# A change to a kernel

A Trainium2 kernel in raw Bass. Each change is traced through the code before it is run; then its result is given, and at the end why.

## The inputs

From the reference program:

~~~python
kernel_name = 'mk_gnn_ffn_d2_gnn_r16_f707b8'
~~~

The reference program's inputs, by name, type and shape:

~~~text
x: float32 [3125, 256]
src: int32 [100000]
dst: int32 [100000]
edge_attr_64: float32 [100000, 64]
L0_gnn_W1: float32 [320, 512]
L0_gnn_b1: float32 [512]
L0_gnn_W2: float32 [512, 256]
L0_gnn_b2: float32 [256]
L0_ffn_gate_w: float32 [256, 16]
L0_ffn_gate_b: float32 [16]
L0_ffn_w1: float32 [16, 256, 512]
L0_ffn_w2: float32 [16, 256, 512]
L0_ffn_w3: float32 [16, 512, 256]
L1_gnn_W: float32 [256, 256]
L1_gnn_b: float32 [256]
L1_ffn_attention_mask: float32 [8, 1, 1, 256]
L1_ffn_wr: float32 [256, 1]
L1_ffn_br: float32 [1]
L1_ffn_w1: float32 [256, 1024]
L1_ffn_b1: float32 [1024]
L1_ffn_w2: float32 [1024, 256]
L1_ffn_b2: float32 [256]
~~~

## The kernel

This version passes the check below. Parts that the changes do not touch are left out, as marked.

~~~python
from contextlib import ExitStack
import concourse.bass as bass
from concourse import mybir
ALU = mybir.AluOpType
ACT = mybir.ActivationFunctionType
AX = mybir.AxisListType
F32 = mybir.dt.float32
BF16 = mybir.dt.bfloat16
F16 = mybir.dt.float16
I32 = mybir.dt.int32
U32 = mybir.dt.uint32
N = 3125
NT = 25
D = 256
NE = 100000
E0 = 782
# ... lines 17 to 28 stand in the diff
LASTROW = (NE - GE) // 8
PADS = NG * GE - NE
# ... lines 31 to 34 left out
NX = 16
HID = 512
NS = 64
# ... lines 38 to 44 left out
LANE0 = (0, 22, 43)
RG = 4
# ... lines 47 to 59 stand in the diff
NSY = 3
NYV = 8
GROUPS3 = [[0]] + [list(range(a, a + 4)) for a in range(1, NR, 4)]
IN3 = [gi for gi, g in enumerate(GROUPS3) for _ in g]
NGR = len(GROUPS)
PORDER = list(range(NGR - 2)) + [NGR - 1, NGR - 2]
PLAST = 4 * NGR - 2
PASSES = [list(range(0, 12)), list(range(12, 20)), list(range(20, 25))]
# ... lines 68 to 70 left out
SETS = [[[0, 1, 2, 3], [4, 5, 6, 7], [8, 9, 10, 11]], [[12, 13, 14, 15], [16, 17, 18, 19]], [[20, 21, 22], [23, 24]]]
ALL_SETS = [g for p in SETS for g in p]
# ... lines 73 to 80 stand in the diff
RS3 = RS2 + len(COMB)
(V_CST, V_DF, V_NM0, V_IDX, V_YIDX, V_SHIFT0, V_COLS, V_M, V_SLOT, V_SLOT1, V_SLOT2, V_EI, V_IDS, V_DEG, V_DINV, V_LOOP, V_TWO, V_RID, V_RID1, V_RID2, V_RID3,
# ... lines 83 to 85 left out
class Cut:
    def __init__(self, arena, at=0):
        self.arena, self.at = arena, at
    def __call__(self, shape, dt=F32):
        n = 1
        for s in shape:
            n *= s
        words = n if dt not in (BF16, F16) else (n + 1) // 2
        assert self.at + words <= HB, (self.at, words)
        v = self.arena[:, self.at:self.at + words]
        self.at += words
        if dt in (BF16, F16):
            v = v.bitcast(dt)[:, 0:n]
        elif dt != F32:
            v = v.bitcast(dt)
        if len(shape) == 2:
            v = v.rearrange("p (a b) -> p a b", b=shape[1])
        elif len(shape) == 3:
            v = v.rearrange("p (a b c) -> p a b c", b=shape[1], c=shape[2])
        return v
class Lane:
    def __init__(self, e):
        self.e, self.got, self.n, self.at = e, {}, {}, None
    def wait_ge(self, sem, val):
        if val > self.got.get(sem.name, 0):
            self.e.wait_ge(sem, val)
            self.got[sem.name] = val
    def done(self, ins, sem):
        ins.then_inc(sem, 1)
        self.n[sem.name] = self.n.get(sem.name, 0) + 1
        self.at = (sem, self.n[sem.name])
        return self.at
    def hold(self):
        if self.at:
            self.wait_ge(*self.at)
def bc(ap, axis, n):
    v = ap.unsqueeze(axis)
    shape = list(v.shape)
    shape[axis] = n
    return v.broadcast_to(shape)
# ... lines 126 to 129 left out
def y_rows(k):
    return min(KR * (k + 1), NT * 128)
def y_groups(k):
    return next(g + 1 for g, tiles in enumerate(COMB) if 128 * (tiles[-1] + 1) >= y_rows(k))
def columns_by(g):
# ... lines 135 to 142 stand in the diff
    with ctx:
        def sb(name, shape, dt=F32):
            return ctx.enter_context(nc.sbuf_tensor(name, shape, dt))
        def sem(name):
            return ctx.enter_context(nc.semaphore(name))
        def sems(name, n):
            return [sem(f"{name}{i}") for i in range(n)]
        PS = [ctx.enter_context(nc.psum_tensor(f"ps{i}", [128, 512], F32)) for i in range(8)]
        X = sb("X", [128, NT, D])
        XB = sb("XB", [128, NT, D])
        ident = sb("ident", [128, 128])
# ... lines 154 to 176 left out
        CB = sb("CB", [128, SLP], BF16)
        BB = sb("BB", [128, SLP], BF16)
# ... lines 179 to 191 left out
        iob2 = sb("iob2", [128, 128, 2], BF16)
# ... lines 193 to 201 left out
        ones16 = sb("ones16", [128, 128], F16)
        padt = sb("padt", [1, 128], I32)
        gf = sb("gf", [128, 1], I32)
        gst = sb("gst", [128, 1])
        cf = sb("cf", [128, 8], I32)
        cst = sb("cst", [128, 8])
# ... lines 208 to 218 stand in the diff
        late = sb("late", [128, NR])
        slo = sb("slo", [128, EC], BF16)
        shi = sb("shi", [128, EC], BF16)
        cn = sb("cn", [128, NT])
        ei = sb("ei", [128, NS], I32)
        newx = sb("newx", [128, NS], I32)
        tok_out = sb("tok_out", [128, NS], U32)
# ... lines 226 to 232 stand in the diff
        dc_d = nc.dram_tensor("dc_scr", [CH * 128], I32).ap()
        sc_d = nc.dram_tensor("sc_scr", [CH * 128], I32).ap()
        cnt_d = nc.dram_tensor("cnt_scr", [SLP], F32).ap()
# ... lines 236 to 242 stand in the diff
        sel = ca([NQ])
        h128 = ca([NQ])
        assert ca.at <= D + 3 * EC + NT * 256
        ca = Cut(arena, D + 3 * EC + NT * 256)
# ... lines 247 to 250 left out
        sp2 = ca([KR])
# ... lines 252 to 261 left out
        ringf = ring.rearrange("p a (r f) -> p a r f", f=64)
# ... lines 263 to 274 stand in the diff
        Bf = Sg.bitcast(F32)
        ca = Cut(arena, 10240)
        cWn = ca([2, D])
        weights_at = ca.at
        CT = ca([2, 512])
# ... lines 280 to 292 left out
        ca = Cut(arena, mlp_end)
        idb = ca([NT, 2], BF16)
        M = ca([NX, NT, 2], BF16)
        inc = ca([NX, NT])
        place = ca([NX, NT, 2])
        full = ca([NX], I32)
# ... lines 299 to 311 stand in the diff
        yb = ca([4, D])
        ca2 = Cut(arena, ca.at)
        W3 = Cut(arena, 3072)([NW, 4, D])
        ca = Cut(arena)
# ... lines 316 to 321 left out
        mov = Cut(arena, 3072 + NT * 128)([NT * 2, 64, 2], BF16)
        ca3 = Cut(arena, 3072 + NT * 256)
        ids1, ids2, ids3 = ca3([NS]), ca3([NS]), ca3([NS])
        assert ca3.at <= 10240
# ... lines 326 to 339 stand in the diff
        gr = Cut(arena, ca.at)([RG * 2, 512])
        assert ca.at + RG * 2 * 512 <= HB - NAB * ABW // 2
        AT = ca([3, 2, 512])
        identY = ca([128])
# ... lines 344 to 347 left out
        ca = Cut(arena)
# ... lines 349 to 372 left out
        gid = ca([NR], U32)
# ... lines 374 to 380 stand in the diff
        ld_ring = sems("ld_ring", RA)
        st_A = sems("st_A", NEV)
        st_y = sems("st_y", NSY)
        ld_yv = sems("ld_yv", NYV)
        st_xt = sem("st_xt")
# ... lines 386 to 389 left out
        ld_ab = sems("ld_ab", NAB)
# ... lines 391 to 396 stand in the diff
            "xn", "yh", "set", "xh3", "xt3", "h3"))
        (v_own, v_once, v_pad, v_goff, v_cmp, v_drel, v_r1, v_oh, v_lo, v_agg, v_hp, v_ohl, v_x1, v_ag1, v_nm1, v_lg, v_ex,
         v_hid, v_yb, v_onehot, v_c2, v_ag2, v_nm2, v_yl, v_set, v_x3, v_ag3, v_nm3, v_res, v_cnt3,
         v_y) = (sem("v_" + n) for n in (
# ... lines 401 to 403 left out
        (p_once, p_drel, p_seg, p_part, p_deg, p_xt, p_tp, p_hid, p_out, p_gt, p_gm, p_xT, p_h1, p_h2, p_y,
         p_cols, p_adj, p_k, p_conv, p_tot, p_xt3, p_h3, p_y3) = (sem("p_" + n) for n in (
            "once", "drel", "seg", "part", "deg", "xt", "tp", "hid", "out", "gt", "gm", "xT", "h1", "h2", "y",
            "cols", "adj", "k", "conv", "tot", "xt3", "h3", "y3"))
        def sync_program(eng):
# ... lines 409 to 411 left out
            eng.dma_start(Di[96:NG - 1, :], row(dst[96 * GE:cut0])).then_inc(ld_D, 16)
            eng.dma_start(Di[NG - 1:NG, PADS:GE], row(dst[cut0:NE])).then_inc(ld_D, 16)
# ... lines 414 to 416 left out
            e.wait_ge(g_iota, 1)
            eng.dma_start(Di[NG - 1:NG, 0:PADS], neg1[:, :]).then_inc(ld_D, 16)
            e.wait_ge(v_goff, 1)
            cut1 = (CH - 1) * 128
            for k in range(NQ):
                e.wait_ge(p_seg, k - RA + 1)
# ... lines 423 to 431 left out
                if k in (20, 22):
# ... lines 433 to 436 left out
                    e.wait_ge(g_iota, 7)
# ... lines 438 to 446 left out
                if k == 17:
                    eng.dma_start(b2g[:, :], row(gb2).broadcast_to([128, D])).then_inc(ld_w0, 16)
                if k == 18:
                    eng.dma_start(gw[:, :, :], gate_w.rearrange("(k p) n -> p k n", p=128)).then_inc(ld_w0, 16)
                if k == 19:
                    eng.dma_start(gb[:, :], row(gate_b).broadcast_to([128, NX])).then_inc(ld_w0, 16)
                if k == 21:
                    e.wait_ge(a_once, A_CNT)
                    eng.dma_start(row(cnt_d), counts[0:1, :]).then_inc(st_cnt, 16)
                if k == 24:
# ... lines 457 to 463 stand in the diff
                    for a, b in ((0, 112), (112, 127)):
                        eng.dma_start(srci[a:b, 0:E0], src[a * E0:b * E0].rearrange("(p c) -> p c", c=E0)).then_inc(ld_src, 16)
                    eng.dma_start(srci[127:128, 0:EL], src[127 * E0:NE].rearrange("(p c) -> p c", c=EL)).then_inc(ld_src, 16)
                if k == 30:
                    eng.dma_start(cbr[:, :], row(cb).broadcast_to([128, D])).then_inc(ld_w1, 16)
                    eng.dma_start(wrr[:, :], wr.rearrange("d o -> o d").broadcast_to([128, D])).then_inc(ld_w1, 16)
                if k == 32:
                    eng.dma_start(brr[:, :], br.rearrange("(a n) -> a n", a=1).broadcast_to([128, 1])).then_inc(ld_w1, 16)
                    eng.dma_start(fb1c[:, :], fb1.rearrange("(c p) -> p c", p=128), allow_slow_non_contiguous=True).then_inc(ld_w1, 16)
                    eng.dma_start(fb2r[:, :], row(fb2).broadcast_to([128, D])).then_inc(ld_w1, 16)
                if k == 40:
                    e.wait_ge(g_iota, G_SEG)
                    for j in range(2):
                        eng.dma_start(y2_d[j * NT * 128 + N:(j + 1) * NT * 128, :], azf[0:NT * 128 - N, 0:D]).then_inc(st_zero, 16)
            e.wait_ge(v_agg, NGR)
            eng.dma_start(cWn, cW.rearrange("(k p) n -> p k n", p=128)).then_inc(ld_cw, 16)
            for g in GROUPS:
                a, b = g[0], g[-1] + 1
                e.wait_ge(a_xh1, b)
                eng.dma_start(xt_d[a * 128:b * 128, :].rearrange("(t p) d -> p t d", p=128), XB[:, a:b, :]).then_inc(st_xt, 16)
            def expert_weights(i):
                s, m = i % NW, lane_slot(i)
                e.wait_ge(v_once, V_EI)
                e.wait_ge(v_once, V_SLOT)
# ... lines 488 to 498 left out
                e.wait_ge(p_once, P_IDS)
                fresh = eng.value_load(newx[0:1, m:m + 1], min_val=0, max_val=1)
                with eng.If(fresh):
                    r = eng.value_load(ei[0:1, m:m + 1], min_val=0, max_val=NX - 1)
                    eng.dma_start(W3[:, s, :, :], ev3[:, bass.ds(r * 4, 4), :]).then_inc(ld_e3[s], 16)
                with eng.Else():
                    eng.sem_inc(ld_e3[s], 16)
# ... lines 506 to 526 stand in the diff
            while 2 * (m + 1) <= G0:
                adjacency_out(m)
                m += 1
            for i in range(NS + 1):
# ... lines 531 to 533 left out
                if i and i - 1 + NW < NS:
                    expert_weights(i - 1 + NW)
# ... lines 536 to 542 stand in the diff
                a, b = COMB[g][0], COMB[g][-1] + 1
                for i in range(4):
# ... lines 545 to 551 stand in the diff
                    eng.dma_start(gr[:, 2 * (g % RG):2 * (g % RG) + b - a, j * D:(j + 1) * D],
# ... lines 553 to 577 left out
        def pool_program(eng):
            e = Lane(eng)
            def iota(ap, pattern, sem_, base=0, cm=0):
                eng.iota(ap, pattern=pattern, base=base, channel_multiplier=cm,
                         allow_small_or_imprecise_dtypes=True).then_inc(sem_, 1)
# ... lines 583 to 602 stand in the diff
            iota(io16[:, :], [[1, NX]], g_iota)
            iota(io25[:, :], [[128, NT]], g_iota)
            iota(iob25[:, :], [[1, NT]], g_iota)
            iota(iob2[:, :, :], [[1, 128], [0, 2]], g_iota)
            iota(io64[:, :], [[128, NS]], g_iota)
            iota(iop1[:, :], [[0, 1]], g_iota, base=1, cm=1)
            iota(iotk[:, :, :], [[1, NT], [NT, 2]], g_iota)
            eng.memset(notfirst[:, :, 1:NT], 1.0).then_inc(g_iota, 1)
            eng.memset(notfirst[:, :, 0:1], 0.0).then_inc(g_iota, 1)
# ... lines 612 to 617 stand in the diff
                e.wait_ge(st_xt, 16 * NGR)
# ... lines 619 to 631 left out
            for k in range(KT):
                for g in range(y_groups(k)):
# ... lines 634 to 640 stand in the diff
                a, b = g[0], g[-1] + 1
                e.wait_ge(v_res, b)
                eng.dma_start(xh_d[a * 128:b * 128, :].rearrange("(t p) d -> p t d", p=128), XB[:, a:b, :]).then_inc(st_x3, 16)
# ... lines 644 to 652 left out
            def pull(r, into, frm, sem_):
                e.wait_ge(v_once, V_GID)
                e.wait_ge(st_x3, 16 * 2 * NP_)
                e.wait_ge(p_k, KT * len(PASSES))
# ... lines 657 to 662 left out
            def result(r):
                e.wait_ge(v_y, r + 1)
                e.wait_ge(v_once, V_SID)
# ... lines 666 to 690 left out
        def scalar_program(eng):
# ... lines 692 to 695 left out
            def x_turned(t):
                e.wait_ge(p_xt, t + 1)
                eng.activation(XB[:, t, :], PS[7][:, 0:256], ACT.Identity).then_inc(a_xt, 1)
            def parts_out(*units):
                for u in units:
                    g, bank = PORDER[u // 4], 6 if u == PLAST + 1 else u % 4
                    e.wait_ge(p_part, units[-1] + 1)
                    e.wait_ge(a_xt, GROUPS[g][-1] + 1)
                    eng.activation(part_of(g, u % 4), PS[bank][:, 0:128 * len(GROUPS[g])], ACT.Identity).then_inc(a_part, 1)
            e.wait_ge(v_goff, 2)
# ... lines 706 to 713 stand in the diff
                for u in range(PLAST):
# ... lines 715 to 717 left out
                e.wait_ge(p_seg, m + 1)
# ... lines 719 to 722 left out
                eng.activation(agg[:, bass.ds(window, 1), :].rearrange("p a b -> p (a b)"), PS[4 + m % 3][:, 0:65],
                               ACT.Identity).then_inc(a_seg, 1)
# ... lines 725 to 729 left out
                for t in range(2 * (m - SQ_AT), min(2 * (m - SQ_AT) + 2, NT)):
                    if t >= 0:
                        e.wait_ge(v_once, V_NM0)
# ... lines 733 to 735 left out
                if m == SQ_AT + 13:
                    e.wait_ge(a_sq, NT)
                    eng.activation(rs[:, :], mv[:, :, 1], ACT.Sqrt, bias=epsc[:, 0:1], scale=1.0 / D).then_inc(a_rs, 1)
                if XT_AT - 1 <= m < XT_AT - 1 + NT:
                    e.wait_ge(v_once, V_SHIFT0)
                    normalize(m - XT_AT + 1, a_xh0)
            def turned(gi):
                if gi < NGR:
# ... lines 744 to 747 left out
                    eng.activation(CT[0:64, gi % 2, 0:n], PS[7][0:64, 0:n], ACT.Identity).then_inc(a_ct, 1)
            def gate_in(gi, c):
                if 0 <= gi < NGR:
# ... lines 751 to 754 left out
                    eng.activation(XT1[:, c, 0:n], PS[c][:, 0:n], ACT.Identity).then_inc(a_xt1, 1)
# ... lines 756 to 783 left out
            eng.dma_start(f1, fw1.rearrange("(k p) n -> p k n", p=128)).then_inc(ld_f, 16)
# ... lines 785 to 794 stand in the diff
                e.wait_ge(p_xT, i + 1)
                e.wait_ge(p_h2, i - 1)
                eng.activation(xT[:, i % 2, :], PS[4][:, 0:256], ACT.Identity).then_inc(a_xT, 1)
            def adjacency(first, end):
                for h in range(2 * first, 2 * end):
                    m = h // 4
# ... lines 801 to 808 stand in the diff
            for i in range(NS):
                if i + 1 < NS:
# ... lines 811 to 816 left out
            e.wait_ge(v_once, V_DEG)
            eng.activation(dinv[:, :], dinv[:, :], ACT.Sqrt).then_inc(a_once, 1)
            for gi, g in enumerate(COMB):
# ... lines 820 to 824 left out
                for t in g:
                    normalize(t, a_xn)
                    e.wait_ge(a_xn, t + 1)
                    e.wait_ge(p_y, NS)
                    e.wait_ge(p_h2, NS)
                    eng.activation(yhl[:, t, 0:256], XB[:, t, :], ACT.Identity, scale=YS).then_inc(a_yh, 1)
            q = 0
            for n in range(len(PASSES)):
                e.wait_ge(p_k, KT * (n + 1))
                for g in SETS[n]:
# ... lines 835 to 841 stand in the diff
                    e.wait_ge(v_ag3, b)
# ... lines 843 to 847 left out
            def selected_turned(gi):
                n = 128 * len(GROUPS3[gi])
                for c in range(2):
                    e.wait_ge(p_xt3, 2 * gi + c + 1)
                    e.wait_ge(p_h3, 8 * (gi - 1))
                    e.wait_ge(p_k, KT * len(PASSES))
                    eng.activation(XT3[:, gi % 2, c, 0:n], PS[c][:, 0:n], ACT.Identity).then_inc(a_xt3, 1)
# ... lines 855 to 865 left out
        def vector_program(eng):
            e = Lane(eng)
            def own(ins):
                e.done(ins, v_own)
# ... lines 870 to 888 left out
            e.wait_ge(g_iota, 5)
# ... lines 890 to 904 left out
            e.wait_ge(p_once, P_STA)
            own(eng.tensor_scalar(tmp, PS[7][:, 0:NQ], -1.0, None, ALU.add))
            e.hold()
            e.done(eng.tensor_scalar(goff, tmp, 128.0, float(LASTROW), ALU.mult, ALU.min), v_goff)
            e.done(eng.tensor_scalar(sel[0:NG, :], tmp[0:NG, :], iop[0:NG, 0:1], None, ALU.is_equal), v_once)
            own(eng.tensor_tensor(hq, ioq, tmp, ALU.subtract))
            e.hold()
# ... lines 912 to 927 stand in the diff
                e.wait_ge(g_iota, G_SEG)
                e.wait_ge(ld_cnt, 32)
# ... lines 930 to 941 stand in the diff
                if half == 0:
                    e.wait_ge(ld_src, 48)
                    own(eng.tensor_scalar(s1, srci, 7, None, ALU.logical_shift_right))
# ... lines 945 to 949 left out
            def rest_one(k):
# ... lines 951 to 953 left out
                e.wait_ge(p_seg, k - DB + 2)
# ... lines 955 to 963 left out
            e.wait_ge(g_iota, 8)
            e.wait_ge(v_drel, 2)
            for k in range(0, NQ, 2):
# ... lines 967 to 969 left out
                e.wait_ge(p_seg, k - DB + 2)
# ... lines 971 to 1011 left out
            for gi in range(NGR + 2):
# ... lines 1013 to 1044 left out
                        own(eng.max_index(mi[:, t, :], mx[:, t, :], lg[:, t, :]))
                if gi in (1, 2):
# ... lines 1047 to 1062 stand in the diff
            e.hold()
            own(eng.scalar_tensor_tensor(idb[:, NT - 1, :], bc(padc[:, 0], 1, 2), 100.0, idb[:, NT - 1, :], ALU.mult, ALU.add))
            e.hold()
            e.done(eng.tensor_tensor(M, bc(iob2[:, 0:NX, :], 2, NT), bc(idb, 1, NX), ALU.is_equal), v_once)
            e.done(eng.tensor_tensor(two_e[:, :, :], mx[:, :, 0:2], bc(mx[:, :, 0], 2, 2), ALU.subtract), v_ex)
            e.wait_ge(p_once, P_POS)
# ... lines 1069 to 1115 left out
            e.wait_ge(p_once, P_IDS)
# ... lines 1117 to 1124 left out
            e.done(eng.tensor_scalar(tok_in[:, :], ids3, -1.0, 0.0, ALU.add, ALU.max), v_once)
            own(eng.tensor_scalar(ids2, ids1, 0.0, 100000.0, ALU.is_equal, ALU.mult))
# ... lines 1127 to 1142 stand in the diff
                if c < NCS:
# ... lines 1144 to 1241 left out
            for n in range(len(PASSES)):
                e.wait_ge(p_k, KT * (n + 1))
                for g in SETS[n]:
# ... lines 1245 to 1251 stand in the diff
                        conv_weights(q - 1)
# ... lines 1253 to 1265 left out
            e.wait_ge(g_iota, G_ALL)
# ... lines 1267 to 1309 left out
            e.wait_ge(p_once, P_TWO)
# ... lines 1311 to 1344 left out
            e.wait_ge(p_once, P_RID)
# ... lines 1346 to 1353 left out
            for gi, g in enumerate(GROUPS3):
# ... lines 1355 to 1361 left out
                for r in g:
# ... lines 1363 to 1365 left out
                    e.wait_ge(ld_xs[gi], 16 * (NS // 4 + len(g)))
# ... lines 1367 to 1369 left out
        def tensor_program(eng):
            e = Lane(eng)
            e.wait_ge(v_cmp, 1)
            eng.matmul(PS[7][:, 0:NQ], ones[0:NG, :], cmpg[0:NG, :], start=True, stop=True).then_inc(p_once, 1)
            e.wait_ge(v_once, V_DF)
            for hf in range(2):
                for r in range(4):
                    ins = eng.matmul(PS[4 + hf][:, r * NQ:(r + 1) * NQ], Dr[:, 4 * hf + r, :], sel[0:NG, :], start=True, stop=True)
# ... lines 1378 to 1385 stand in the diff
            for k in range(3):
                chunks_of_slots(k)
            def x_turned(t):
# ... lines 1389 to 1392 left out
                eng.transpose(PS[7][:, 128:256], XB[:, t, 128:256], ident[:, :]).then_inc(p_xt, 1)
            def x_part(h):
                u, i = h // 2, h % 2
                g, c = GROUPS[PORDER[u // 4]], u % 4
                bank = 6 if u == PLAST + 1 else c
                e.wait_ge(v_once, V_YIDX)
# ... lines 1399 to 1405 left out
            for m in range(NQ):
# ... lines 1407 to 1420 left out
                ins.then_inc(p_seg, 1)
                if m % 2 and 3 <= m < 13:
                    chunks_of_slots(m // 2 + 2)
                if m == 29:
# ... lines 1425 to 1431 stand in the diff
                    if m == part_slot(h):
                        x_part(h)
            def turn(bank, tiles, src_of, parts, sem_):
# ... lines 1435 to 1497 left out
            e.wait_ge(v_once, V_M)
            for b, lhs in ((1, onesb), (0, upto)):
                for k in range(2):
                    ins = eng.matmul(PS[b][:, 0:NX * NT], lhs[:, :], Mk[:, :, k], start=(k == 0), stop=(k == 1))
            ins.then_inc(p_once, 1)
            e.wait_ge(v_once, V_COLS)
# ... lines 1504 to 1513 stand in the diff
            for a in range(2):
# ... lines 1515 to 1517 left out
            ins.then_inc(p_once, 1)
            for q, (a, b) in enumerate(OHS):
                e.wait_ge(v_once, (V_SLOT, V_SLOT1, V_SLOT2)[q])
# ... lines 1521 to 1525 left out
            ins.then_inc(p_once, 1)
# ... lines 1527 to 1533 stand in the diff
                for g in range(first, end):
                    e.wait_ge(a_once, A_CW)
                    e.wait_ge(v_onehot, g + 1)
# ... lines 1537 to 1545 stand in the diff
                if c < NCS:
# ... lines 1547 to 1594 left out
            def conv_mm(q):
                for t in ALL_PAIRS[q]:
# ... lines 1597 to 1599 left out
                    e.wait_ge(v_set, u + 1)
                    e.wait_ge(v_x3, t - 1)
                    for c in range(2):
# ... lines 1603 to 1609 stand in the diff
                    o = n * KT + k
# ... lines 1611 to 1617 stand in the diff
                        if u == 6:
                            e.wait_ge(v_x3, 12)
                        at = 128 * (g[0] - tiles[0])
# ... lines 1621 to 1627 left out
                    if k == LOOP_AT:
                        e.wait_ge(v_once, V_LOOP)
                        for t in tiles:
                            u = SET_OF[t]
# ... lines 1632 to 1638 stand in the diff
            for i in range(len(PAIRS[-1])):
                conv_mm(NP_ - len(PAIRS[-1]) + i)
            def total(r):
                n = 1 if r == 0 else 15 if r < 8 else 7
                e.wait_ge(v_cnt3, r + 1)
                e.wait_ge(v_set, len(ALL_SETS))
# ... lines 1645 to 1647 left out
            e.wait_ge(v_once, V_TWO)
            eng.matmul(PS[5][:, 0:2 * NT], tri[:, :], two, start=True, stop=True)
            eng.matmul(PS[6][:, 0:2 * NT], onesb[:, :], two, start=True, stop=True).then_inc(p_once, 1)
            e.wait_ge(v_x3, NT)
            for t in range(NT):
                e.wait_ge(v_once, V_RID + t // 8)
                ins = eng.matmul(PS[2][:, 0:2 * NR], ohr[:, t // 4, :, t % 4], rid[:, t, :], start=(t == 0), stop=(t == NT - 1))
            ins.then_inc(p_once, 1)
# ... lines 1656 to 1666 left out
            for gi, g in enumerate(GROUPS3):
# ... lines 1668 to 1677 left out
                for j, r in enumerate(g):
# ... lines 1679 to 1682 left out
                    e.wait_ge(v_once, V_SID)
# ... lines 1684 to 1713 left out
~~~

## The check

Each version is built for the chip and then run in the instruction-level simulator with its race detector on. The run must end, and the outputs must be finite and agree with the reference within bounds. A version can fail by a data race, a semaphore race, a deadlock, NaN or inf, wrong values, a read of memory that it has not written, or a refusal by the build. The simulator fills memory that was never written with NaN and refuses most reads of bytes that still belong to an earlier tile.

## Change 1, to the kernel above

~~~diff
--- before.py
+++ after.py
@@ -17,12 +17,18 @@
 EL = NE - 127 * E0
 EC = 784
 CH = 782
-SL = 1848
-SLP = 1920
+LN = 64
+NH = 49
+AR = 2 * NH
+SL = 2368
+SLP = 2432
 NSB = SLP // 128
-NB8 = SL // 8
-KT = 44
-KR = 126
+NCQ = (NSB + 3) // 4
+MID = SLP // 2
+NB16 = SL // 16
+KT = 37
+KR = 128
+KS = KR // 2
 GE = 1024
 NG = 98
 NQ = NG + NT - 1
@@ -47,13 +53,13 @@
 NAB = 8
 AB0 = 3
 NEV = 4
-OHR = 8
+OHR = 4
 ABANK = (5, 7, 1)
 SUM_AT, SQ_AT, XT_AT, PART_AT = 4, 20, 41, 47
 NCS = EC // 8
 OHS = ((0, 9), (9, 18), (18, NT))
-G0 = 4
-HB = 28600
+G0 = 2
+HB = 28080
 SHIFTS = (27, 23, 19, 15, 11, 7, 3, 0)
 GROUPS = [list(range(a, min(a + 4, NT))) for a in range(0, NT, 4)]
 COMB = [[0], [1]] + [list(range(a, min(a + 2, NT))) for a in range(2, NT, 2)]
@@ -73,8 +79,9 @@
 SET_OF = [u for u, g in enumerate(ALL_SETS) for _ in g]
 SBANK = [(0, 1), (2, 3), (4, 5), (6, 7), (0, 1), (4, 5), (2, 3)]
 SROOM = [0, 1, 2, 0, 1, 2, 0]
+CNT_BANK = (0, 1, 2, 3, 7)
 OBANK = [2] * 12 + [6] * 8 + [0] * 5
-LOOP_AT = 36
+LOOP_AT = 30
 ABW = 128 * len(PASSES[0])
 RS1 = 1
 RS2 = RS1 + NGR
@@ -135,8 +142,10 @@
     return NAB + max(0, 7 * (g - 4) // 5)
 def part_slot(h):
     return PART_AT + 4 * h // 3
+def set_width(g):
+    return min(128 * len(g), NH * LN - 128 * g[0])
 def before_slot(i, q):
-    return G0 + ((NB8 - G0) * (4 * i + q)) // (4 * NS)
+    return G0 + ((NB16 - G0) * (4 * i + q)) // (4 * NS)
 def program(nc, x, src, dst, attr, gW1, gb1, gW2, gb2, gate_w, gate_b, ew1, ew2, ew3,
             cW, cb, amask, wr, br, fw1, fb1, fw2, fb2, out):
     ctx = ExitStack()
@@ -208,11 +217,11 @@
         ioc = sb("ioc", [128, 8])
         ioj = sb("ioj", [128, NSB])
         us1 = sb("us1", [128, NSB])
-        n75 = sb("n75", [128, NSB])
+        n98 = sb("n98", [128, NSB])
         cidx = sb("cidx", [128, NSB], U32)
         nod = sb("nod", [128, KT])
         spread = sb("spread", [128, KR])
-        cnt42 = sb("cnt42", [128, KT])
+        cnt64 = sb("cnt64", [128, KT])
         cnt128 = sb("cnt128", [128, NSB])
         yidx = sb("yidx", [128, KT], U32)
         tab = sb("tab", [128, 8, 15], I32)
@@ -226,7 +235,7 @@
         arena = sb("arena", [128, HB])
         xt_d = nc.dram_tensor("xt_scr", [NT * 128, D], F32).ap()
         y2_d = nc.dram_tensor("y2_scr", [NT * 256, D], F32).ap()
-        a_d = nc.dram_tensor("a_scr", [SL * 75 * 128], F16).ap()
+        a_d = nc.dram_tensor("a_scr", [SL * AR * LN], F16).ap()
         xh_d = nc.dram_tensor("xh_scr", [NT * 128, D], F32).ap()
         x3_d = nc.dram_tensor("x3_scr", [NT * 128, D], F32).ap()
         y_d = nc.dram_tensor("y_scr", [NT * 128, 512], F16).ap()
@@ -236,7 +245,7 @@
         ca = Cut(arena)
         azf = ca([D])
         srci, s1, s2 = (ca([EC], I32) for _ in range(3))
-        flags = ca([5, SLP], F16)
+        flags = ca([4, SLP], F16)
         ioq = ca([NQ])
         cmpg = ca([NQ])
         tmp = ca([NQ])
@@ -263,12 +272,13 @@
         r1f = r1.rearrange("p a (r f) -> p a r f", f=64)
         Dr = Df[0:NG, :].rearrange("g (p r) -> g r p", r=8)
         attr_v = attr.rearrange("(a r) f -> a (r f)", r=8)
-        TOP = HB - 3 * SLP
+        TOP = HB - 2 * SLP
         assert ca.at <= TOP
         io16j = Cut(arena, TOP)([SLP], F16)
         counts = Cut(arena, TOP + SLP // 2)([SLP])
         ca = Cut(arena, TOP)
-        Hg = ca([NSB, 128], I32)
+        Hg = Cut(arena)([NSB, 128], I32)
+        assert NSB * 128 <= D + 3 * EC
         Dg = ca([NSB, 128], I32)
         Sg = ca([NSB, 128], I32)
         Cf = Dg.bitcast(F32)
@@ -299,13 +309,14 @@
         end = ca([NX])
         base = ca([NX])
         slot = ca([NT * 2])
-        cmp = ca([NS, NX])
+        cmp = CT.rearrange("p a b -> p (a b)").rearrange("p (a b) -> p a b", b=NX)
         iv = ca([2, NT * 2], I32)
         sv = ca([2, NT, 2], BF16)
         Mk = M.rearrange("p e t k -> p (e t) k")
         incf = inc.rearrange("p e t -> p (e t)")
         notf = notfirst.rearrange("p e t -> p (e t)")
-        assert ca.at <= TOP
+        routing_end = ca.at
+        assert routing_end <= TOP
         ca = Cut(arena, weights_at)
         W1 = ca([NW, 2, HID])
         W2 = ca([NW, 2, HID])
@@ -326,14 +337,19 @@
         ev1 = ew1.rearrange("e (k p) n -> p (e k) n", p=128)
         ev2 = ew2.rearrange("e (k p) n -> p (e k) n", p=128)
         ev3 = ew3.rearrange("e (k p) n -> p (e k) n", p=128)
-        ohc = ca2([4 * OHR, 75, 2], BF16)
-        ohb = ca2([4 * OHR, 128, 2], BF16)
+        ohb = ca2([8 * OHR, LN, 2], BF16)
+        ohc_at = ca2.at
+        ohc = ca2([8 * OHR, 128, 2], BF16)
+        ohc0 = Cut(arena, ohc_at)([8 * OHR * 128])
+        assert routing_end <= ohc_at
         ohb_end = ca2.at
         ohl = ca2([4 * 4, 128, 2], BF16)
         ohh = ca2([4 * 4, NT, 2], BF16)
-        ev = Cut(arena, 6144)([NEV, 16, 128], F16)
+        ev = Cut(arena, 6144)([NEV, 32, LN], F16)
         ca = Cut(arena)
         yv = ca([KT, 512], F16)
+        assert ca.at <= 11264
+        ca = Cut(arena, 11264)
         yhl = ca([NT, 512], F16)
         ab = Cut(arena, HB - NAB * ABW // 2)([NAB, ABW], F16)
         assert HB - NAB * ABW // 2 + AB0 * ABW // 2 >= ohb_end
@@ -374,7 +390,7 @@
         sid = ca([NR], U32)
         wg = ca([NR])
         p3 = pos3.rearrange("p a b -> p (a b)")
-        assert ca.at <= KT * 256 + NT * 256
+        assert ca.at <= 11264 + NT * 256
         ld_src, ld_w0, ld_w1, ld_f, ld_cw, ld_x = (sem("ld_" + n) for n in ("src", "w0", "w1", "f", "cw", "x"))
         st_dc, st_zero, st_cnt, ld_cnt, ld_D, ld_DS = (
             sem(n) for n in ("st_dc", "st_zero", "st_cnt", "ld_cnt", "ld_D", "ld_DS"))
@@ -391,6 +407,7 @@
         st_x3, st_out, st_fin = sem("st_x3"), sem("st_out"), sem("st_fin")
         ld_xg = sems("ld_xg", len(GROUPS3))
         g_iota = sem("g_iota")
+        g_pad = sem("g_pad")
         (a_part, a_seg, a_cry, a_sum, a_sq, a_rs, a_xh0, a_xt, a_ct, a_ht, a_xh1, a_xt1, a_once, a_cols, a_xT, a_silu, a_adj,
          a_xn, a_yh, a_set, a_xh3, a_xt3, a_h3) = (sem("a_" + n) for n in (
             "part", "seg", "cry", "sum", "sq", "rs", "xh0", "xt", "ct", "ht", "xh1", "xt1", "once", "cols", "xT", "silu", "adj",
@@ -457,7 +474,7 @@
                     e.wait_ge(st_cnt, 16)
                     eng.dma_start(cnt128[:, :], cnt_d.rearrange("(k p) -> p k", p=128),
                                   allow_slow_non_contiguous=True).then_inc(ld_cnt, 16)
-                    eng.dma_start(cnt42[0:42, :], cnt_d[0:SL].rearrange("(k s) -> s k", s=42),
+                    eng.dma_start(cnt64[0:KS, :], cnt_d[0:SL].rearrange("(k s) -> s k", s=KS),
                                   allow_slow_non_contiguous=True).then_inc(ld_cnt, 16)
                 if k == 26:
                     e.wait_ge(v_pad, 2)
@@ -506,21 +523,20 @@
             for i in range(NW):
                 expert_weights(i)
             def adjacency_out(m):
-                n = min(16, SL - 16 * m)
-                e.wait_ge(a_adj, 4 * m + n // 4)
-                eng.dma_start(a_d[m * 16 * 75 * 128:(m * 16 + n) * 75 * 128].rearrange("(s p b) -> p s b", p=75, b=128),
-                              ev[0:75, m % NEV, 0:n, :]).then_inc(st_A[m % NEV], 16)
+                e.wait_ge(a_adj, 4 * m + 4)
+                eng.dma_start(a_d[m * 32 * AR * LN:(m + 1) * 32 * AR * LN].rearrange("(s p b) -> p s b", p=AR, b=LN),
+                              ev[0:AR, m % NEV, :, :]).then_inc(st_A[m % NEV], 16)
             def adjacency(n, k):
                 o = n * KT + k
-                cols = len(PASSES[n]) * 128
+                cols = set_width(PASSES[n])
                 for i in range(NEV):
-                    e.wait_ge(st_A[i], 16 * len(range(i, ((42 * k + 41) // 16) + 1, NEV)))
+                    e.wait_ge(st_A[i], 16 * len(range(i, 2 * k + 2, NEV)))
                 e.wait_ge(p_deg, NCS)
                 if o + AB0 >= NAB:
-                    e.wait_ge(p_adj, SL // 4)
+                    e.wait_ge(p_adj, SL // 8)
                 e.wait_ge(p_k, o - NAB + 1)
                 eng.dma_start(ab[0:KR, (o + AB0) % NAB, 0:cols],
-                              a_d.rearrange("(r c) -> r c", c=NT * 128)[k * KR:(k + 1) * KR,
+                              a_d.rearrange("(r c) -> r c", c=NH * LN)[k * KR:(k + 1) * KR,
                                                                       PASSES[n][0] * 128:PASSES[n][0] * 128 + cols]
                               ).then_inc(ld_ab[o % NAB], 16)
             m = 0
@@ -536,7 +552,7 @@
                 if i == NS - 2:
                     for k in range(NAB - AB0):
                         adjacency(0, k)
-            while 16 * m < SL:
+            while 32 * m < SL:
                 adjacency_out(m)
                 m += 1
             def pairs_in(g):
@@ -545,7 +561,7 @@
                     e.wait_ge(st_ys[i], 16 * (NS // 4))
                 e.wait_ge(st_zero, 32)
                 e.wait_ge(p_y, NS)
-                e.wait_ge(p_adj, SL // 4)
+                e.wait_ge(p_adj, SL // 8)
                 if g >= RG:
                     e.wait_ge(v_c2, 2 * (COMB[g - RG][-1] + 1))
                 for j in range(2):
@@ -583,20 +599,20 @@
             eng.memset(neg1[:, :], -1).then_inc(g_iota, 1)
             iota(iop[:, :], [[0, 1]], g_iota, cm=1)
             iota(ioq, [[1, NQ]], g_iota)
-            iota(ioc[:, :], [[1, 8]], g_iota, cm=8)
+            iota(ioc[:, :], [[1, 8]], g_iota, base=-MID, cm=8)
             iota(iof[:, :], [[1, 128]], g_iota)
-            iota(io16j, [[1, SLP]], g_iota)
+            iota(io16j, [[1, SLP]], g_iota, base=-MID)
             eng.memset(padt[:, :], PADNODE).then_inc(g_iota, 1)
             iota(iob4[:, :, :], [[1, 128], [0, 4]], g_iota)
             iota(ioj[:, :], [[128, NSB]], g_iota, cm=1)
-            iota(nod[:, :], [[KR, KT]], g_iota, base=3, cm=1)
-            iota(spread[:, :], [[1, KR]], g_iota, cm=-3)
+            iota(nod[:, :], [[KR, KT]], g_iota, base=2, cm=1)
+            iota(spread[:, :], [[1, KR]], g_iota, cm=-2)
             eng.memset(azf, 0.0).then_inc(g_iota, 1)
             e.wait_ge(v_once, V_IDX)
             e.wait_ge(st_dc, 96)
             for into, frm in ((Dg, dc_d), (Sg, sc_d)):
                 for k in range(NSB):
-                    e.wait_ge(p_seg, 30 + 3 * (k + NSB * (into is Sg)))
+                    e.wait_ge(p_seg, 30 + 12 * (k + NSB * (into is Sg)) // 5)
                     eng.indirect_dma_start(into[:, k, :], None, frm.rearrange("(i c) -> i c", c=128),
                                            bass.IndirectOffsetOnAxis(ap=cidx[:, k:k + 1], axis=0)).then_inc(ld_DS, 16)
             e.wait_ge(p_tp, 1)
@@ -612,6 +628,8 @@
             iota(tab[:, 7, :], [[1, 15]], g_iota, base=1)
             iota(late[:, :], [[128, NR]], g_iota, cm=1)
             eng.memset(onesb[:, :], 1.0).then_inc(g_iota, 1)
+            e.wait_ge(p_cols, 2 * NCQ)
+            eng.memset(ohc0, 0.0).then_inc(g_pad, 1)
             def tokens(i):
                 m = lane_slot(i)
                 e.wait_ge(v_once, V_IDS)
@@ -634,7 +652,7 @@
                     e.wait_ge(st_y[g % NSY], 16 * (g // NSY + 1))
                 e.wait_ge(p_k, k - NYV + 1)
                 for i in range(NEV):
-                    e.wait_ge(st_A[i], 16 * len(range(i, (SL + 15) // 16, NEV)))
+                    e.wait_ge(st_A[i], 16 * len(range(i, SL // 32, NEV)))
                 eng.indirect_dma_start(yv[0:KR, k, :], None, y_d[0:y_rows(k), :],
                                        bass.IndirectOffsetOnAxis(ap=yidx[0:KR, k:k + 1], axis=0)).then_inc(ld_yv[k % NYV], 16)
             def results(g):
@@ -706,8 +724,9 @@
             for m in range(NQ):
                 if m == 13:
                     e.wait_ge(p_once, P_CNT)
-                    for q in range(4):
-                        ins = eng.activation(counts[0:1, 480 * q:480 * q + 480], PS[q][0:1, 0:480], ACT.Identity)
+                    for q, bank in enumerate(CNT_BANK):
+                        n = min(512, SLP - 512 * q)
+                        ins = eng.activation(counts[0:1, 512 * q:512 * q + n], PS[bank][0:1, 0:n], ACT.Identity)
                     ins.then_inc(a_once, 1)
                 if XT_AT + 1 <= m < XT_AT + 1 + NT:
                     x_turned(m - XT_AT - 1)
@@ -785,10 +804,10 @@
             eng.dma_start(f2, fw2.rearrange("(k p) n -> p k n", p=128)).then_inc(ld_f, 16)
             for h in range(2):
                 to = (CB, BB)[h]
-                for q in range(4):
+                for q in range(NCQ):
                     n = min(512, SLP - 512 * q)
-                    e.wait_ge(p_cols, 4 * h + q + 1)
-                    eng.activation(to[:, 512 * q:512 * q + n], PS[4 + q % 2][:, 0:n], ACT.Identity).then_inc(a_cols, 1)
+                    e.wait_ge(p_cols, NCQ * h + q + 1)
+                    eng.activation(to[:, 512 * q:512 * q + n], PS[4 + (NCQ * h + q) % 2][:, 0:n], ACT.Identity).then_inc(a_cols, 1)
             e.wait_ge(p_once, P_CW)
             eng.activation(cWT[:, :, :], PS[7][:, :].rearrange("p (a b) -> p a b", b=256), ACT.Identity, scale=1.0 / YS).then_inc(a_once, 1)
             def tokens_turned(i):
@@ -801,8 +820,8 @@
                     e.wait_ge(p_adj, h + 1)
                     if m >= NEV:
                         e.wait_ge(st_A[m % NEV], 16 * (m // NEV))
-                    eng.activation(ev[0:75, m % NEV, 4 * (h % 4):4 * (h % 4) + 4, :],
-                                   PS[ABANK[h % 3]][0:75, :].rearrange("p (s b) -> p s b", b=128),
+                    eng.activation(ev[0:AR, m % NEV, 8 * (h % 4):8 * (h % 4) + 8, :],
+                                   PS[ABANK[h % 3]][0:AR, :].rearrange("p (s b) -> p s b", b=LN),
                                    ACT.Identity).then_inc(a_adj, 1)
             adjacency(0, G0)
             tokens_turned(0)
@@ -835,7 +854,7 @@
                     u = SET_OF[g[0]]
                     if u > 2:
                         e.wait_ge(p_conv, ALL_SETS[u - 3][-1] + 1)
-                    eng.activation(AT[:, SROOM[u], 0, 0:128 * len(g)], PS[SBANK[u][0]][:, 0:128 * len(g)],
+                    eng.activation(AT[:, SROOM[u], 0, 0:set_width(g)], PS[SBANK[u][0]][:, 0:set_width(g)],
                                    ACT.Identity).then_inc(a_set, 1)
                 for pr in PAIRS[n]:
                     a, b = pr[0], pr[-1] + 1
@@ -912,16 +931,14 @@
             own(eng.tensor_tensor(keep[:, 1:NQ], hq[:, 1:NQ], hq[:, 0:NQ - 1], ALU.is_equal))
             e.done(eng.tensor_copy(hqi, hq), v_goff)
             own(eng.tensor_scalar(h128, hq, 128.0, None, ALU.mult))
-            own(eng.tensor_scalar(cf[:, :], cf[:, :], 2731, None, ALU.mult))
-            e.hold()
-            own(eng.tensor_scalar(cf[:, :], cf[:, :], 13, None, ALU.logical_shift_right))
+            own(eng.tensor_scalar(cf[:, :], cf[:, :], 1, None, ALU.logical_shift_right))
             e.hold()
             own(eng.tensor_tensor(cst[:, :], cf[:, :], ioc[:, :], ALU.add))
             e.hold()
             def chunks_begun(k):
                 e.wait_ge(g_iota, 6)
-                e.wait_ge(p_seg, k // 5)
-                e.done(eng.tensor_scalar(flags[0:NG, k % 5, :], io16j[0:NG, :], cst[0:NG, k:k + 1], None, ALU.is_ge), v_cmp)
+                e.wait_ge(p_seg, (0, 1, 5)[(k >= 4) + (k >= 7)])
+                e.done(eng.tensor_scalar(flags[0:NG, k % 4, :], io16j[0:NG, :], cst[0:NG, k:k + 1], None, ALU.is_ge), v_cmp)
             for k in range(3):
                 chunks_begun(k)
             def columns_one():
@@ -930,12 +947,12 @@
                 own(eng.tensor_tensor(us1[:, :], cnt128[:, :], ioj[:, :], ALU.subtract))
                 own(eng.tensor_scalar(sp2, spread[:, :], 0.0, None, ALU.is_ge))
                 e.hold()
-                own(eng.scalar_tensor_tensor(spread[:, :], spread[:, :], 2.0, sp2, ALU.is_le, ALU.mult))
-                own(eng.tensor_scalar(n75[:, :], us1[:, :], 75.0, -75.0, ALU.mult, ALU.add))
+                own(eng.scalar_tensor_tensor(spread[:, :], spread[:, :], 1.0, sp2, ALU.is_le, ALU.mult))
+                own(eng.tensor_scalar(n98[:, :], us1[:, :], float(AR), -float(AR), ALU.mult, ALU.add))
                 e.done(eng.tensor_scalar(cidx[:, :], cnt128[:, :], -1.0, None, ALU.add), v_once)
             def rows_of_y():
                 e.wait_ge(p_once, P_ROW)
-                own(eng.scalar_tensor_tensor(nod[0:KR, :], PS[2][0:KR, 0:KT], -3.0, nod[0:KR, :], ALU.mult, ALU.add))
+                own(eng.scalar_tensor_tensor(nod[0:KR, :], PS[2][0:KR, 0:KT], -2.0, nod[0:KR, :], ALU.mult, ALU.add))
                 e.hold()
                 e.done(eng.tensor_scalar(yidx[0:KR, :], nod[0:KR, :], float(NT * 128 - 1), None, ALU.min), v_once)
             def sources(half):
@@ -1047,16 +1064,17 @@
                     sources(gi - 1)
                 if gi == 3:
                     e.wait_ge(ld_DS, 16 * 2 * NSB)
-                    own(eng.tensor_scalar(Hg, Sg, 7, None, ALU.logical_shift_right))
+                    e.wait_ge(st_zero, 32)
+                    own(eng.tensor_scalar(Hg, Sg, 6, None, ALU.logical_shift_right))
                 if gi == 4:
                     e.hold()
-                    own(eng.scalar_tensor_tensor(Cf, Dg, 25.0, Hg, ALU.mult, ALU.add))
+                    own(eng.scalar_tensor_tensor(Cf, Dg, float(NH), Hg, ALU.mult, ALU.add))
                 if gi == 5:
                     e.hold()
-                    own(eng.scalar_tensor_tensor(Bf, Hg, -128.0, Sg, ALU.mult, ALU.add))
+                    own(eng.scalar_tensor_tensor(Bf, Hg, -float(LN), Sg, ALU.mult, ALU.add))
                 if gi == 6:
                     e.hold()
-                    e.done(eng.tensor_tensor(Cf, Cf, bc(n75[:, :], 2, 128), ALU.add), v_once)
+                    e.done(eng.tensor_tensor(Cf, Cf, bc(n98[:, :], 2, 128), ALU.add), v_once)
             e.wait_ge(g_iota, G_ALL)
             e.hold()
             own(eng.tensor_copy(idb, mi[:, :, 0:2]))
@@ -1127,16 +1145,17 @@
             e.hold()
             own(eng.scalar_tensor_tensor(tok_out[:, :], ids1, -1.0, ids2, ALU.add, ALU.add))
             def onehots(g):
-                e.wait_ge(a_cols, 8)
+                e.wait_ge(a_cols, 2 * NCQ)
+                e.wait_ge(g_pad, 1)
                 e.wait_ge(p_adj, 2 * (g - OHR + 1))
-                o = 4 * (g % OHR)
-                cols = [c[:, 8 * g:8 * g + 8].rearrange("p (g r) -> p g r", r=2) for c in (CB, BB)]
-                own(eng.tensor_tensor(ohc[:, o:o + 4, :, :], bc(iob2[:, 0:75, :], 1, 4), bc(cols[0], 2, 75), ALU.is_equal))
-                e.done(eng.tensor_tensor(ohb[:, o:o + 4, :, :], bc(iob2[:, :, :], 1, 4), bc(cols[1], 2, 128), ALU.is_equal),
+                o = 8 * (g % OHR)
+                cols = [c[:, 16 * g:16 * g + 16].rearrange("p (g r) -> p g r", r=2) for c in (CB, BB)]
+                own(eng.tensor_tensor(ohc[:, o:o + 8, 0:AR, :], bc(iob2[:, 0:AR, :], 1, 8), bc(cols[0], 2, AR), ALU.is_equal))
+                e.done(eng.tensor_tensor(ohb[:, o:o + 8, :, :], bc(iob2[:, 0:LN, :], 1, 8), bc(cols[1], 2, LN), ALU.is_equal),
                        v_onehot)
             made = [0]
             def make_until(n):
-                while made[0] < min(n, NB8):
+                while made[0] < min(n, NB16):
                     onehots(made[0])
                     made[0] += 1
             def count_step(c):
@@ -1245,7 +1264,7 @@
                     u = SET_OF[g[0]]
                     if u > 2:
                         e.wait_ge(p_conv, ALL_SETS[u - 3][-1] + 1)
-                    e.done(eng.tensor_copy(AT[:, SROOM[u], 1, 0:128 * len(g)], PS[SBANK[u][1]][:, 0:128 * len(g)]), v_set)
+                    e.done(eng.tensor_copy(AT[:, SROOM[u], 1, 0:set_width(g)], PS[SBANK[u][1]][:, 0:set_width(g)]), v_set)
                 for i in range(len(PAIRS[n])):
                     conv_sums(q)
                     if i:
@@ -1378,8 +1397,9 @@
                 ins.then_inc(p_drel, 1)
             def chunks_of_slots(k):
                 e.wait_ge(v_cmp, k + 2)
-                for q in range(4):
-                    ins = eng.matmul(PS[q][0:1, 0:480], ones16[0:NG, 0:1], flags[0:NG, k % 5, 480 * q:480 * q + 480],
+                for q, bank in enumerate(CNT_BANK):
+                    n = min(512, SLP - 512 * q)
+                    ins = eng.matmul(PS[bank][0:1, 0:n], ones16[0:NG, 0:1], flags[0:NG, k % 4, 512 * q:512 * q + n],
                                      start=(k == 0), stop=(k == 7))
                 if k == 7:
                     ins.then_inc(p_once, 1)
@@ -1425,7 +1445,7 @@
                     e.wait_ge(v_once, V_IDX)
                     e.wait_ge(ld_cnt, 32)
                     e.wait_ge(a_once, A_CNT)
-                    eng.matmul(PS[2][0:KR, 0:KT], spread[0:42, :], cnt42[0:42, :], start=True, stop=True).then_inc(p_once, 1)
+                    eng.matmul(PS[2][0:KR, 0:KT], spread[0:KS, :], cnt64[0:KS, :], start=True, stop=True).then_inc(p_once, 1)
                 if XT_AT <= m < XT_AT + NT:
                     x_turned(m - XT_AT)
                 for h in range(2 * PLAST):
@@ -1504,10 +1524,10 @@
             e.wait_ge(a_ht, 4 * NGR)
             e.wait_ge(v_x1, NT)
             for h in range(2):
-                for q in range(4):
-                    e.wait_ge(a_cols, 4 * h + q - 1)
+                for q in range(NCQ):
+                    e.wait_ge(a_cols, NCQ * h + q - 1)
                     for k in range(4 * q, min(4 * q + 4, NSB)):
-                        ins = eng.transpose(PS[4 + q % 2][:, 128 * (k % 4):128 * (k % 4) + 128], (Cf, Bf)[h][:, k, :], ident[:, :])
+                        ins = eng.transpose(PS[4 + (NCQ * h + q) % 2][:, 128 * (k % 4):128 * (k % 4) + 128], (Cf, Bf)[h][:, k, :], ident[:, :])
                     ins.then_inc(p_cols, 1)
             e.wait_ge(ld_cw, 16)
             e.wait_ge(a_ct, NGR)
@@ -1527,7 +1547,7 @@
             def tokens_turned(i):
                 e.wait_ge(ld_xs[i % 4], 16 * (i // 4 + 1))
                 e.wait_ge(a_xT, i)
-                e.wait_ge(a_cols, 8)
+                e.wait_ge(a_cols, 2 * NCQ)
                 eng.transpose(PS[4][:, 0:128], xsb[:, i % 4, 0:128], ident[:, :])
                 eng.transpose(PS[4][:, 128:256], xsb[:, i % 4, 128:256], ident[:, :]).then_inc(p_xT, 1)
             def adjacency(first, end):
@@ -1537,9 +1557,9 @@
                     for x_ in range(2):
                         h = 2 * g + x_
                         e.wait_ge(a_adj, h - 2)
-                        for r in range(4 * x_, 4 * x_ + 4):
-                            o = 4 * (g % OHR) + r // 2
-                            ins = eng.matmul(PS[ABANK[h % 3]][0:75, 128 * (r % 4):128 * (r % 4) + 128], ohc[:, o, :, r % 2],
+                        for r in range(8 * x_, 8 * x_ + 8):
+                            o = 8 * (g % OHR) + r // 2
+                            ins = eng.matmul(PS[ABANK[h % 3]][:, LN * (r % 8):LN * (r % 8) + LN], ohc[:, o, :, r % 2],
                                              ohb[:, o, :, r % 2], start=True, stop=True)
                         ins.then_inc(p_adj, 1)
             def count(c):
@@ -1603,7 +1623,7 @@
                         ins = eng.matmul(PS[OBANK[t] + t % 2][:, 0:256], AT[:, SROOM[u], c, o * 128:(o + 1) * 128],
                                          cWT[:, c, :], start=(c == 0), stop=(c == 1))
                     ins.then_inc(p_conv, 1)
-            e.wait_ge(a_adj, SL // 4)
+            e.wait_ge(a_adj, SL // 8)
             e.wait_ge(v_yb, NS)
             for n, tiles in enumerate(PASSES):
                 for k in range(KT):
@@ -1611,7 +1631,7 @@
                     e.wait_ge(ld_ab[o % NAB], 16 * (o // NAB + 1))
                     e.wait_ge(ld_yv[k % NYV], 16 * (k // NYV + 1))
                     for g in SETS[n]:
-                        u, w = SET_OF[g[0]], 128 * len(g)
+                        u, w = SET_OF[g[0]], set_width(g)
                         if u == 4:
                             e.wait_ge(a_set, 3)
                             e.wait_ge(v_set, 3)
@@ -1632,7 +1652,8 @@
                             e.wait_ge(a_xn, t + 1)
                             for c in range(2):
                                 o_ = 128 * (t - ALL_SETS[u][0])
-                                eng.matmul(PS[SBANK[u][c]][:, o_:o_ + 128], XB[:, t, c * 128:(c + 1) * 128], identY,
+                                w = min(128, set_width(ALL_SETS[u]) - o_)
+                                eng.matmul(PS[SBANK[u][c]][:, o_:o_ + w], XB[:, t, c * 128:(c + 1) * 128], identY[:, 0:w],
                                            start=False, stop=False)
                     if n and k % 6 == 4 and k // 6 < len(PAIRS[n - 1]):
                         conv_mm(sum(len(p) for p in PAIRS[:n - 1]) + k // 6)
~~~

### Trace

1. The diff in order.
- Constants: 2 nodes and 49 blocks of 64 columns per slot (`AR` = 98), `SL` 2368, `SLP` 2432, `NSB` 19, `NCQ` 5, `NB16` 148, `KT` 37, `KR` 128, `OHR` 4, `G0` 2, `HB` 28080.
- `set_width`, `before_slot`; `n98`, `cnt64`; `a_d` resized.
- Arena: `flags` 4 deep, `Hg` at word 0, `TOP` = `HB` - 2·`SLP`, `cmp` over `CT`, `ohb`/`ohc` swapped, `ohc0`, `ev` reshaped, `yhl` fixed at 11264.
- `g_pad`; sync stores and loads of `a_d`; pool iotas, gather pacing and a memset.
- Slot counts in banks 0-3 and 7; columns over 5 chunks per half; 64-wide adjacency matmuls.
- Narrower last set in PE, ACT and DVE.

2. Slot arithmetic. Slots needed are at most 782 + 3124//2 + 1 = 2345, and `SL` is 2368 = 37·64 = 74·32 = 148·16. `a_d` holds 2368·98·64 elements, equal to 4736 rows of 3136, and 37·128 = 4736. A row is 2·slot + parity. `nod` starts at 128k + p + 2 and loses 2·count, so it gives 2·(slot - chunk) + parity. `spread` holds p - 2s and keeps values 0 and 1, so 64 slots cover 128 rows, matching `cnt64[0:KS]`. The arithmetic closes.

3. Is the F16 index exact? Slots up to 2431 would exceed 2048, but `base=-MID` shifts the range to -1216..1215, and `ioc` has the same base. The comparison is unchanged. `cf` shifted by 1 is exact division by 2. `PADNODE` is not printed. In the old code, if pad chunks lay past slot 1919, the node was at least 3414; 3414//2 + 782 = 2489, past 2431.

4. `flags` has four rooms. k=4,5,6 wait `p_seg` ≥ 1: chunks 0, 1, 2 are issued before the m loop, so their matmuls precede the first `p_seg`. k=7 reuses chunk 3's room. Chunk 3 is issued after m=3's increment and before m=4's, and the wait is 5. TensorE matmuls complete in program order by the Trainium skill's TensorE page, so reuse is safe. The call sites of later `chunks_begun` are not printed, so a cycle there cannot be shown.

5. Bank 7 for counts. `PS[7][:, 0:NQ]` is read into `tmp`; the first count matmul waits `v_cmp` ≥ 2, signalled after `tmp` and its `hold`. Widths are 512 four times, then 384. ACT reads all five after `P_CNT`. The next printed writer, `x_turned` at m=41, follows the PE wait for `A_CNT` at m=29. No collision appears.

6. Early arena. `flags` ends at 2608 + 4864 = 7472; five `NQ` buffers end at 8082, below 9008. `TOP` is 23216. `io16j` and `counts` use 3648 of 4864 words. `Dg` plus `Sg` use exactly 4864, ending at 28080. Both gathers wait `V_IDX`, which follows `ld_cnt`, hence the store from `counts`, hence every `io16j` read. Overlap is ordered.

7. `Hg` at 0..2432 lies over `azf`, `srci`, `s1` and part of `s2`. Are they dead? The printed `azf` reads are the two zero DMAs, covered by `e.wait_ge(st_zero, 32)`. `sources(0)` and `sources(1)` run at gi 1 and 2 on the same engine, before gi=3. The intervening holds are partly unprinted. Token buffers over word 0 come after `V_IDS`, later than `Bf`. `p_seg` pacing peaks at 30 + 12·37//5 = 118, under 122.

8. `cmp` needs 64·16 = 1024 words; `CT` is 2·512. `W1` begins at `weights_at`, also `CT`'s start. The weight loads wait `V_EI`, which follows the slot comparison that `cmp` serves. `CT`'s PE reads feed the expert choice, so they precede it.

9. Space. `mov` and `ev` placement suggests `NW` = 3. Then `W1`, `W2` end at 16896 and `yb` at 17920; `ohb` takes 2048 words to 19968, `ohc` 4096 to 24064. The limit is 28080 - 6144 + 2304 = 24240. `gr` ends at 11264 + 6400 + 4096 = 21760, under 21936. `yv` needs 9472, under 11264. SBUF per partition: arena -2080 bytes, `CB` and `BB` +2048, the small tables about +4 in raw size: about even. `routing_end` depends on an unprinted `mlp_end`.

10. `ohc0` memset covers 4096 words, all of `ohc`, overlapping `Dg` from 23216. It waits `p_cols` ≥ 10, after every transpose of `Cf` and `Bf`. DVE waits `g_pad` before writing rows 0..97, so lanes 98..127 read zero, never unwritten. Can Pool block the transposes? Its gathers and `g_iota` increments precede the wait, and the printed transposes need none of its later work.

11. Columns: index 5h+q uses bank 4 + (5h+q)%2 and waits `a_cols` ≥ index - 1, the drain of index - 2. C lies in 0..97 for own pairs; bf16 is exact to 256, and larger values stay outside the range.

12. Adjacency. Group 0, h=0: r 0..7 fills 8·64 = 512 columns of bank 5. `o` runs 0..7. Group 4 waits `p_adj` ≥ 2, releasing group 0. Three banks wait `a_adj` ≥ h-2. `ev` m=0 needs `a_adj` 4, m=73 needs 296 = `SL // 8`. Row block k needs stores 2k and 2k+1, matching `range(i, 2 * k + 2, NEV)`; ACT's wait keeps one store per semaphore in flight. The `make_until` arguments are unprinted; with `OHR` 4 a larger lead could stall, but no printed line shows it.

13. Last set [23, 24]: width min(256, 3136 - 2944) = 192; pass 2 loads 576 columns. The loop term uses 64 columns for tile 24. Conversion still reads `AT` columns 192..255; room 0 held set 3, full width, so they are written and finite. They affect nodes 3136 and up, beyond 3125; the pad mask is not printed. `w` is reassigned at every g, so the shadowing is harmless.

14. Nothing fails in the printed lines. The riskiest new access is the Pool memset of `ohc0` over `Dg`; `e.wait_ge(p_cols, 2 * NCQ)` closes it, with `g_pad` on the reading side. Remaining doubt lies in unprinted lead distances and `mlp_end`. A pass is expected.

Verdict before the run: it passes the check (chance of passing: 77 in 100).

### Result

The version passed the check. It also gave the right result on a Trainium2 chip.

## Why change 1 passed

A near version failed with a data race:

~~~text
PsumBankConflict: PSUM bank conflict (core 0): Activation READ(ps4) and the earlier PE WRITE(ps4) both use PSUM bank 4, partitions 0-31, and nothing orders them: the earlier instruction is PE instruction #3485 and engine Activation is only synchronized with PE instructions through #3481.
Prior Instruction I-20014 :  PE Matmult out=[dt.float32@ps4_set+384:[[512, 128], [1, 128]]] in=[dt.float32@ident_set:[[128, 128], [1, 128]], dt.float32@arena_set+26032:[[28080, 128], [1, 128]]] start_tensor_calc=True stop_tensor_calc=True is_transpose=True tile_size=(128, 128) tile_position=(0, 0)  update:S[p_cols]++1
[cut]
~~~

From that version to this one (the hunks that bear on the fault; 3 others are left out):

~~~diff
--- before.py
+++ after.py
@@ -808,5 +808,5 @@
                     n = min(512, SLP - 512 * q)
                     e.wait_ge(p_cols, NCQ * h + q + 1)
-                    eng.activation(to[:, 512 * q:512 * q + n], PS[4 + q % 2][:, 0:n], ACT.Identity).then_inc(a_cols, 1)
+                    eng.activation(to[:, 512 * q:512 * q + n], PS[4 + (NCQ * h + q) % 2][:, 0:n], ACT.Identity).then_inc(a_cols, 1)
             e.wait_ge(p_once, P_CW)
             eng.activation(cWT[:, :, :], PS[7][:, :].rearrange("p (a b) -> p a b", b=256), ACT.Identity, scale=1.0 / YS).then_inc(a_once, 1)
@@ -1528,5 +1528,5 @@
                     e.wait_ge(a_cols, NCQ * h + q - 1)
                     for k in range(4 * q, min(4 * q + 4, NSB)):
-                        ins = eng.transpose(PS[4 + q % 2][:, 128 * (k % 4):128 * (k % 4) + 128], (Cf, Bf)[h][:, k, :], ident[:, :])
+                        ins = eng.transpose(PS[4 + (NCQ * h + q) % 2][:, 128 * (k % 4):128 * (k % 4) + 128], (Cf, Bf)[h][:, k, :], ident[:, :])
                     ins.then_inc(p_cols, 1)
             e.wait_ge(ld_cw, 16)
~~~

The easiest place to break was the column transposes. `NCQ` is now 5, so each half has an odd number of chunks. TensorE waits `e.wait_ge(a_cols, NCQ * h + q - 1)`, which covers the drain of the chunk two back and is safe only if neighbouring chunks use different banks. `PS[4 + (NCQ * h + q) % 2]`, on both the writing and the reading side, keeps them alternating across the halves.

The near version used `PS[4 + q % 2]`. There h=0, q=4 and h=1, q=0 both take bank 4, while the second waits only `a_cols` 4, four drains out of five. The message fits. Its write goes to `ps4_set+384` from `arena_set+26032`, which is 25648 + 3·128, the fourth block of `Bf`. PE #3485 is four transposes after #3481, the last that ACT had waited for. The ACT read is therefore likely the drain of h=0, q=4. In the kernel before the change four chunks per half made `q % 2` equal the parity of 4h+q.

The rule comes from the message and from the Trainium skill's PSUM page: two engines on one bank and quadrant must be ordered. That page says the chip raises an error; no run of the near version on a chip is shown.

The trace in hindsight. The forecast was right. Step 11 decided it: alternating banks with a wait for the drain of index - 2. It did not say that the odd chunk count is what makes `NCQ * h + q` necessary.

Step 12 is false in one place: under "Group 0, h=0" it says "`o` runs 0..7". With r 0..7 and `r // 2`, `o` runs 0..3; 4..7 belong to h=1. The conclusion is unaffected.

Steps 3, 4, 7, 8, 9, 12 and 13 leaned partly on left-out lines or inference: `PADNODE`, later `chunks_begun` calls, holds, expert choice, `NW` and `mlp_end`, `make_until` leads, and the pad mask. The build and run settle that the asserts hold, no deadlock occurs and the output is right for this input.

To carry over. When a change alters how many chunks a two-bank PSUM ping-pong handles per outer pass, check that the bank index follows the same running count as the drain wait, above all where an odd count joins two passes.
